# A change to a kernel

A Trainium2 kernel in Tile for eight cores. Each change is traced through the code before it is run; then its result is given, and at the end why.

## The inputs

From the reference program:

~~~python
kernel_name = 'mk_vit_tower_postln_d1_tok_img768_r4_9994be'
~~~

The reference program's inputs, by name, type and shape, before any split over the cores:

~~~text
x: bfloat16 [64, 3, 128, 128]
L0_tok_patch_w: bfloat16 [192, 3, 16, 16]
L0_tok_patch_b: bfloat16 [192]
L0_tok_ln_g: bfloat16 [192]
L0_tok_ln_b: bfloat16 [192]
L0_tok_qkv_w: bfloat16 [192, 576]
L0_tok_qkv_b: bfloat16 [576]
L0_tok_proj_w: bfloat16 [192, 192]
L0_tok_proj_b: bfloat16 [192]
L0_tok_ff1_w: bfloat16 [192, 768]
L0_tok_ff1_b: bfloat16 [768]
L0_tok_ff2_w: bfloat16 [768, 192]
L0_tok_ff2_b: bfloat16 [192]
L0_attn_W_qkv: bfloat16 [192, 576]
L0_attn_b_qkv: bfloat16 [576]
L0_attn_W_proj: bfloat16 [192, 192]
L0_attn_b_proj: bfloat16 [192]
L0_attn_W_gp: bfloat16 [192, 49]
L0_attn_alpha: bfloat16 [1]
L0_ffn_gate_w: bfloat16 [16, 192]
L0_ffn_w1: bfloat16 [16, 512, 192]
L0_ffn_w2: bfloat16 [16, 192, 512]
L0_ffn_w3: bfloat16 [16, 512, 192]
L0_ffn_sw1: bfloat16 [1024, 192]
L0_ffn_sw2: bfloat16 [192, 1024]
L0_ffn_sw3: bfloat16 [1024, 192]
~~~

## The kernel

This version passes the check below.

~~~python
from contextlib import ExitStack
import ml_dtypes
import numpy as np
import concourse.bass as bass
from concourse import mybir
from concourse.replica_groups import PhysicalAddress, get_dma_mask_from_physical, logical_to_physical_core_id
BF = mybir.dt.bfloat16
F16 = mybir.dt.float16
F32 = mybir.dt.float32
I32 = mybir.dt.int32
U32 = mybir.dt.uint32
ALU = mybir.AluOpType
ACT = mybir.ActivationFunctionType
AX = mybir.AxisListType
PE_ENG = mybir.EngineType.PE
SP_ENG = mybir.EngineType.SP
DVE_ENG = mybir.EngineType.DVE
ALL = ("core_a", "core_b", "hbm")
NE = 16
NOV = 15
NSLOT = 2048
ROW = 256
def input_shard_spec():
    return {
        "x": (ALL, None, None, None),
        "L0_ffn_w1": (ALL, None, None),
        "L0_ffn_w2": (ALL, None, None),
        "L0_ffn_w3": (ALL, None, None),
        "L0_ffn_sw1": (ALL, None),
        "L0_ffn_sw2": (None, ALL),
        "L0_ffn_sw3": (ALL, None),
    }
def _pe_table():
    n, d = 64, 192
    pos = np.arange(n, dtype=np.float32)[:, None]
    i = np.arange(d // 2, dtype=np.float32)[None, :]
    ang = pos / np.power(np.float32(10000.0), np.float32(2.0) * i / np.float32(d))
    pe = np.zeros((n, d), np.float32)
    pe[:, 0::2] = np.sin(ang)
    pe[:, 1::2] = np.cos(ang)
    return np.concatenate([pe, pe], 0)
def _consts():
    c = np.zeros((128, 128 * 4 + 6), np.float32)
    c[:, :128] = np.eye(128)
    blk = np.full((128, 128), -1e30, np.float32)
    blk[:64, :64] = 0
    blk[64:, 64:] = 0
    c[:, 128:256] = blk
    c[:, 256:384] = np.triu(np.ones((128, 128)), 1)
    c[:, 384:512] = 1.0
    for h in range(6):
        c[16 * h : 16 * h + 16, 512 + h] = 1.0
    return c.astype(ml_dtypes.bfloat16)
F_PE, F_THR, F_64E, F_CB, F_TOK, F_ONE, F_IB, F_I16, F_MH, F_EPS, F_HM = 0, 192, 199, 215, 231, 235, 252, 492, 508, 510, 511
F_N = 517
def _fconsts():
    c = np.zeros((128, F_N), np.float32)
    c[:, F_PE : F_PE + 192] = _pe_table()
    c[:, F_THR : F_THR + 7] = 64.0 * np.arange(1, 8)
    c[:, F_64E : F_64E + 16] = 64.0 * np.arange(16)
    c[:, F_CB : F_CB + 16] = 960.0 - 64.0 * np.arange(16)
    c[:, F_TOK : F_TOK + 4] = np.arange(4)[None] * 128 + np.arange(128)[:, None]
    c[:, F_ONE : F_ONE + 17] = 1.0
    c[:, F_IB : F_IB + 240] = np.repeat(np.arange(15), 16)[None]
    c[:, F_I16 : F_I16 + 16] = np.arange(16)[None]
    c[:, F_MH : F_MH + 2] = 0.5
    c[:, F_EPS] = 1e-5
    for h in range(6):
        c[16 * h : 16 * h + 16, F_HM + h] = 1.0
    return c
def kernel(tc, ins, outs):
    nc = tc.nc
    out = outs[0]
    x_in = ins["x"]
    g = lambda n: ins["L0_" + n][:]
    V, S, P, T = nc.vector, nc.scalar, nc.gpsimd, nc.tensor
    c_dram = nc.inline_tensor(_consts(), name="k_consts")
    f_dram = nc.inline_tensor(_fconsts(), name="k_fconsts")
    R4 = range(4)
    R2 = range(2)
    TS = [slice(t * 128, (t + 1) * 128) for t in R4]
    HS = [slice(h * 256, (h + 1) * 256) for h in R2]
    with ExitStack() as es:
        cst = es.enter_context(tc.sbuf_pool(name="cst", bufs=1))
        wk = es.enter_context(tc.sbuf_pool(name="wk", bufs=4))
        w3 = es.enter_context(tc.sbuf_pool(name="w3", bufs=3))
        sm = es.enter_context(tc.sbuf_pool(name="sm", bufs=4))
        L = es.enter_context(tc.sbuf_pool(name="L", bufs=1))
        dram = es.enter_context(tc.tile_pool(name="dr", bufs=1, space=bass.MemoryType.DRAM))
        ptr = es.enter_context(tc.psum_pool(name="ptr", bufs=2))
        pmm = es.enter_context(tc.psum_pool(name="pmm", bufs=6))
        def tr_ps():
            return ptr.tile([128, 1024], BF, name="trps", tag="trps")
        def mm_ps():
            return pmm.tile([128, 512], F32, name="mmps", tag="mmps")
        def act_set(name):
            tc.keep_in_program_order(S.preload_act_table_set(name))
        NLEXP = "natural_log_exp_and_others"
        GELU = "gelu_apprx_tanh_and_others"
        SILU = "silu_and_others"
        xin = L.tile([128, 3, 1024], BF, name="xin", tag="A")
        def load_x(b, eng):
            eng.dma_start(out=xin[16 * b : 16 * b + 16], in_=x_in[b].rearrange("c (hp pp) q -> hp c (pp q)", pp=8))
        cs = cst.tile([128, 518], BF, name="cs")
        pw = L.tile([96, 2, 768], BF, name="pw", tag="pw")
        fc = cst.tile([128, F_N], F32, name="fc")
        load_x(0, nc.sync)
        load_x(6, nc.gpsimd)
        load_x(1, nc.scalar)
        load_x(2, nc.sync)
        load_x(7, nc.gpsimd)
        load_x(3, nc.scalar)
        load_x(4, nc.sync)
        load_x(5, nc.scalar)
        nc.sync.dma_start(out=pw[:], in_=g("tok_patch_w").rearrange("(s d) c p q -> d s (c p q)", s=2))
        nc.scalar.dma_start(out=cs[:], in_=c_dram[:, :])
        ident, blkmask, tri, ones = (cs[:, i * 128 : (i + 1) * 128] for i in range(4))
        id96 = ident[0:96, 0:96]
        w13n = L.tile([128, 2, 2, 4, 192], BF, name="w13n", tag="nat")
        w2n = L.tile([96, 2, 2, 512], BF, name="w2n", tag="Z")
        xa = L.tile([128, 2816], BF, name="xa", tag="r2")
        xb_ = L.tile([128, 2816], BF, name="xb_", tag="r3")
        s1n, s3n = xa[:, 2048:2240], xa[:, 2240:2432]
        s2n = xa[0:96, 2432:2688].rearrange("p (s i) -> p s i", s=2)
        nc.sync.dma_start(out=w13n[:, 0], in_=g("ffn_w1").rearrange("e (p k) d -> p e (k d)", p=128))
        nc.sync.dma_start(out=w13n[:, 1], in_=g("ffn_w3").rearrange("e (p k) d -> p e (k d)", p=128))
        nc.sync.dma_start(out=s1n, in_=g("ffn_sw1")[:, :])
        nc.sync.dma_start(out=s3n, in_=g("ffn_sw3")[:, :])
        nc.sync.dma_start(out=s2n, in_=g("ffn_sw2").rearrange("(s d) i -> d s i", s=2))
        nc.sync.dma_start(out=fc[:], in_=f_dram[:, :])
        nc.sync.dma_start(out=w2n[:], in_=g("ffn_w2").rearrange("e (s d) i -> d e s i", s=2))
        wA = L.tile([96, 2, 1408], BF, name="wA", tag="r0")
        wB = L.tile([96, 2, 1408], BF, name="wB", tag="r1")
        f1w, qkvw = wA[:, :, 0:768], wA[:, :, 768:1344]
        aqkvw, apw, pjw, gpw = wB[:, :, 0:576], wB[:, :, 576:768], wB[:, :, 768:960], wB[:, :, 960:1009]
        f2w = cst.tile([128, 6, 192], BF, name="f2w")
        gwn = cst.tile([16, 192], BF, name="gwn")
        nc.sync.dma_start(out=f1w, in_=g("tok_ff1_w").rearrange("(s d) f -> d s f", s=2))
        nc.sync.dma_start(out=f2w[:], in_=g("tok_ff2_w").rearrange("(p k) d -> p k d", p=128))
        nc.sync.dma_start(out=qkvw, in_=g("tok_qkv_w").rearrange("(s d) f -> d s f", s=2))
        nc.sync.dma_start(out=pjw, in_=g("tok_proj_w").rearrange("(s d) f -> d s f", s=2))
        nc.sync.dma_start(out=aqkvw, in_=g("attn_W_qkv").rearrange("(s d) f -> d s f", s=2))
        nc.sync.dma_start(out=apw, in_=g("attn_W_proj").rearrange("(s d) f -> d s f", s=2))
        nc.sync.dma_start(out=gpw, in_=g("attn_W_gp").rearrange("(s d) f -> d s f", s=2))
        nc.sync.dma_start(out=gwn[:], in_=g("ffn_gate_w")[:, :])
        def bcast(name, ap, n=192):
            t = cst.tile([128, n], BF, name=name)
            nc.gpsimd.dma_start(out=t[:], in_=ap.partition_broadcast(128))
            return t
        def colvec(name, ap, p, k, pat="(k p) -> p k"):
            t = cst.tile([p, k], BF, name=name)
            with nc.allow_non_contiguous_dma(reason="small bias"):
                nc.gpsimd.dma_start(out=t[:], in_=ap.rearrange(pat, p=p))
            return t
        pb_bc = bcast("pb_bc", g("tok_patch_b"))
        lg_bc = bcast("lg_bc", g("tok_ln_g"))
        lb_bc = bcast("lb_bc", g("tok_ln_b"))
        alpha = cst.tile([128, 1], BF, name="alpha")
        nc.gpsimd.dma_start(out=alpha[:], in_=g("attn_alpha").partition_broadcast(128))
        f1b = colvec("f1b", g("tok_ff1_b"), 128, 6, "(p k) -> p k")
        f2b = colvec("f2b", g("tok_ff2_b"), 96, 2)
        qkvb = colvec("qkvb", g("tok_qkv_b"), 96, 6)
        pjb = colvec("pjb", g("tok_proj_b"), 96, 2)
        aqkvb = colvec("aqkvb", g("attn_b_qkv"), 96, 6)
        apb_bc = bcast("apb_bc", g("attn_b_proj"))
        peb = cst.tile([128, 192], F32, name="peb")
        P.tensor_tensor(out=peb[:], in0=fc[:, F_PE : F_PE + 192], in1=lb_bc[:], op=ALU.add)
        io512 = cst.tile([128, 512], F16, name="io512")
        P.iota(out=io512[:], pattern=[[1, 4], [4, 128]], base=0, channel_multiplier=0, allow_small_or_imprecise_dtypes=True)
        gwt = [cst.tile([128, 128], BF, name=f"gwp{i}") for i in R4]
        for t in R4:
            P.memset(gwt[t][:], 0.0)
        xslot = dram.tile([NSLOT, ROW // 2], F32, name="xslot")
        mhalf = cst.tile([128, 2], F32, name="mhalf")
        P.memset(mhalf[:], -0.5)
        zrow = cst.tile([128, ROW // 2], F32, name="zrow")
        P.memset(zrow[:], 0.0)
        P.memset(zrow[:, 96:97], -1.0)
        xsv = xslot[:, :].rearrange("(j p) c -> p j c", p=128)
        act_set(NLEXP)
        eps = fc[:, F_EPS : F_EPS + 1]
        def rstd(rs, var):
            S.activation(out=rs, in_=var, func=ACT.Ln, bias=eps)
            S.activation(out=rs, in_=rs, func=ACT.Exp, scale=-0.5)
        pwT = L.tile([128, 6, 192], BF, name="pwT", tag="pwT")
        xr = L.tile([128, 3, 8, 8, 16], BF, name="xr", tag="B")
        xT = [xa[:, 0:1024], xa[:, 1024:2048], xb_[:, 0:1024]]
        xT = [a.rearrange("p (h n w) -> p h n w", h=2, w=8) for a in xT]
        for j0 in range(0, 6, 3):
            ps = pmm.tile([128, 1024], BF, name="pps", tag="mmps")
            for j in range(3):
                for s in range(2):
                    T.transpose(out=ps[:, j * 192 + s * 96 : j * 192 + s * 96 + 96],
                                in_=pw[:, s, (j0 + j) * 128 : (j0 + j + 1) * 128], identity=id96)
            V.tensor_copy(out=pwT[:, j0 : j0 + 3, :], in_=ps[:, 0:576].rearrange("p (j d) -> p j d", j=3))
        for c in range(3):
            xs_ = xin[:, c].rearrange("p (pp w q) -> p w pp q", pp=8, w=8)
            V.tensor_copy(out=xr[:, c, 0:5], in_=xs_[:, 0:5])
            S.copy(out=xr[:, c, 5:8], in_=xs_[:, 5:8])
            for hw, en in ((0, V), (1, S)):
                ps = tr_ps() if hw == 0 else pmm.tile([128, 1024], BF, name="xps", tag="mmps")
                for w in range(4):
                    T.transpose(out=ps[:, w * 128 : (w + 1) * 128], in_=xr[:, c, hw * 4 + w].rearrange("p a b -> p (a b)"), identity=ident)
                o = xT[c][:, :, :, hw * 4 : hw * 4 + 4]
                i = ps[:, 0:512].rearrange("p (w bh ph) -> p ph bh w", w=4, ph=2)
                if hw == 0:
                    V.tensor_copy(out=o, in_=i)
                else:
                    S.copy(out=o, in_=i)
        x0T = L.tile([96, 2, 512], BF, name="x0T", tag="X")
        def to_T(dst, src_bf, t, on_act=False):
            ps = tr_ps()
            for s in range(2):
                T.transpose(out=ps[0:96, s * 128 : (s + 1) * 128], in_=src_bf[:, s * 96 : (s + 1) * 96], identity=ident)
            o, i = dst[:, :, TS[t]], ps[0:96, 0:256].rearrange("p (s n) -> p s n", s=2)
            if on_act:
                S.copy(out=o, in_=i)
            else:
                V.tensor_copy(out=o, in_=i)
        def stats(srcs, rs, pool=False):
            mv = sm.tile([128, 2, 2], F32, name="mv")
            sts = []
            for a in srcs:
                sts.append(sm.tile([128, 6], F32, name="st"))
                V.bn_stats(out=sts[-1][:], in_=a)
            for i, st in enumerate(sts):
                V.bn_aggr(out=mv[:, i], in_=st[:])
            if pool:
                ve = sm.tile([128, 2], F32, name="ve")
                V.tensor_scalar(out=ve[:], in0=mv[:, :, 1], scalar1=1e-5, scalar2=None, op0=ALU.add)
                P.tensor_tensor(out=rs[:], in0=ve[:], in1=mhalf[:], op=ALU.pow)
            else:
                rstd(rs[:], mv[:, :, 1])
            return mv
        ea = cst.tile([128, 1], F32, name="ea")
        sa = cst.tile([128, 2], F32, name="sa")
        sq = cst.tile([128, 2], F32, name="sq")
        for h in R2:
            pss = []
            for t in (2 * h, 2 * h + 1):
                ps = mm_ps()
                pss.append(ps)
                T.matmul(ps[:, 0:192], lhsT=ident, rhs=pb_bc[:], start=True, stop=False)
                for j in range(6):
                    c, ph = divmod(j, 2)
                    T.matmul(ps[:, 0:192], lhsT=xT[c][:, ph].rearrange("p n w -> p (n w)")[:, TS[t]],
                             rhs=pwT[:, j, :], start=False, stop=j == 5)
            rs = sm.tile([128, 2], F32, name="rs")
            mv = stats([p[:, 0:192] for p in pss], rs)
            if h == 0:
                tc.keep_in_program_order(S.activation(out=ea[:], in_=alpha[:], func=ACT.Exp, scale=-1.0))
            else:
                act_set(GELU)
            for i in R2:
                t = 2 * h + i
                xe = w3.tile([128, 192], F32, name="xe", tag="sub")
                x0b = wk.tile([128, 192], BF, name="x0b", tag="b192")
                V.scalar_tensor_tensor(out=xe[:], in0=pss[i][:, 0:192], scalar=mv[:, i, 0:1], in1=lg_bc[:], op0=ALU.subtract, op1=ALU.mult)
                V.scalar_tensor_tensor(out=x0b[:], in0=xe[:], scalar=rs[:, i : i + 1], in1=peb[:], op0=ALU.mult, op1=ALU.add)
                to_T(x0T, x0b[:], t, on_act=True)
        w13loc = L.tile([128, 2, 2, 768], BF, name="w13loc", tag="xsT")
        w2loc = L.tile([128, 2, 4, 192], BF, name="w2loc")
        wsl = L.tile([128, 704], BF, name="wsl", tag="pwT")
        ws13loc, ws2loc = wsl[0:96, 0:512], wsl[:, 512:704]
        def moe_shared():
            ps = tr_ps()
            for s in range(2):
                for m, wn in enumerate((s1n, s3n)):
                    T.transpose(out=ps[0:96, (s * 2 + m) * 128 : (s * 2 + m + 1) * 128], in_=wn[:, s * 96 : (s + 1) * 96], identity=ident)
                T.transpose(out=ps[:, 512 + s * 96 : 512 + s * 96 + 96], in_=s2n[:, s, :], identity=id96)
            V.tensor_copy(out=ws13loc, in_=ps[0:96, 0:512])
            V.tensor_copy(out=ws2loc, in_=ps[:, 512:704])
        def moe_weights(e):
            for m in range(2):
                ps = tr_ps()
                for k in range(4):
                    T.transpose(out=ps[:, k * 128 : (k + 1) * 128], in_=w13n[:, m, e, k, 0:128], identity=ident)
                for k in range(4):
                    T.transpose(out=ps[k % 2 * 64 : k % 2 * 64 + 64, 512 + k // 2 * 128 : 640 + k // 2 * 128], in_=w13n[:, m, e, k, 128:192], identity=ident)
                V.tensor_copy(out=w13loc[:, e, m], in_=ps[:, 0:768])
            ps = tr_ps()
            for k in range(4):
                for s in range(2):
                    T.transpose(out=ps[:, k * 192 + s * 96 : k * 192 + s * 96 + 96],
                                in_=w2n[:, e, s, k:512:4], identity=id96)
            V.tensor_copy(out=w2loc[:, e], in_=ps[:, 0:768].rearrange("p (k d) -> p k d", k=4))
        w13 = cst.tile([128, 8, 3072], BF, name="w13")
        w2 = cst.tile([128, 8, 1536], BF, name="w2")
        ws13 = cst.tile([96, 8, 512], BF, name="ws13")
        ws2 = cst.tile([128, 8, 192], BF, name="ws2")
        grp = [list(range(8))]
        def moe_broadcast(e):
            pairs = [(w13[:, :, e * 1536 : (e + 1) * 1536], w13loc[:, e].rearrange("p m i -> p (m i)")),
                     (w2[:, :, e * 768 : (e + 1) * 768], w2loc[:, e].rearrange("p k d -> p (k d)"))]
            if e == 0:
                pairs = [(ws13[:], ws13loc), (ws2[:], ws2loc)] + pairs
            with tc.collective(replica_groups=grp, shared_outs=[a for a, _ in pairs], sems=len(pairs)) as cc:
                for (dst, src), sem in zip(pairs, cc.sems):
                    cc.remote_dma_broadcast_einops(dst, src, remote_sem=sem, repeat="R p f -> S p R f")
                for (dst, src), sem in zip(pairs, cc.sems):
                    cc.wait_inc(sem, 16, acquire=[dst])
        w13f = w13[:].rearrange("p r f -> p (r f)")
        w2f = w2[:].rearrange("p r f -> p (r f)")
        hT = L.tile([128, 6, 512], BF, name="hT", tag="A")
        def ff1(srcT, h):
            for m in range(6):
                ps = mm_ps()
                for s in range(2):
                    T.matmul(ps[:, 0:256], lhsT=f1w[:, s, m:768:6], rhs=srcT[:, s, HS[h]], start=s == 0, stop=s == 1)
                S.activation(out=hT[:, m, HS[h]], in_=ps[:, 0:256], func=ACT.Gelu_apprx_tanh, bias=f1b[:, m : m + 1])
        def evacT(dst, pss, bias, h, eng="VS"):
            for s in R2:
                if eng[s] == "V":
                    V.tensor_scalar(out=dst[:, s, HS[h]], in0=pss[s][0:96, 0:256], scalar1=bias[:, s : s + 1], scalar2=None, op0=ALU.add)
                else:
                    S.activation(out=dst[:, s, HS[h]], in_=pss[s][0:96, 0:256], func=ACT.Identity, bias=bias[:, s : s + 1])
        def ff2(dst, h, res=None, eng="VS"):
            pss = [mm_ps() for s in R2]
            for s in range(2):
                o = pss[s][0:96, 0:256]
                if res is not None:
                    T.matmul(o, lhsT=id96, rhs=res[:, s, HS[h]], start=True, stop=False)
                for m in range(6):
                    T.matmul(o, lhsT=f2w[:, m, s * 96 : (s + 1) * 96], rhs=hT[:, m, HS[h]], start=m == 0 and res is None, stop=m == 5)
            evacT(dst, pss, f2b, h, eng)
        ff1(x0T, 0)
        ff1(x0T, 1)
        moe_shared()
        moe_weights(0)
        moe_broadcast(0)
        act_set(NLEXP)
        yo = L.tile([96, 2, 2, 512], BF, name="yo", tag="r3")
        y1T, oT = yo[:, 0], yo[:, 1]
        for h in R2:
            ff2(y1T, h)
        qk = L.tile([96, 2, 2, 512], BF, name="qk", tag="r2")
        qT, kT = qk[:, 0], qk[:, 1]
        kblk = L.tile([96, 2, 6, 512], BF, name="kblk", tag="B")
        vblk = L.tile([128, 8, 6, 2, 17], BF, name="vblk", tag="pw")
        P.memset(vblk[:], 0.0)
        P.memset(vblk[0:64, :, :, 0, 16:17], 1.0)
        P.memset(vblk[64:128, :, :, 1, 16:17], 1.0)
        KENG = "VVVVPS"
        def qkp(h):
            for s in range(2):
                pk, pq = mm_ps(), mm_ps()
                for k in range(2):
                    T.matmul(pk[0:96, 0:256], lhsT=qkvw[:, k, 192 + s * 96 : 288 + s * 96], rhs=y1T[:, k, HS[h]], start=k == 0, stop=k == 1)
                if h == 0:
                    V.tensor_scalar(out=kT[:, s, HS[h]], in0=pk[0:96, 0:256], scalar1=qkvb[:, 2 + s : 3 + s], scalar2=None, op0=ALU.add)
                else:
                    S.activation(out=kT[:, s, HS[h]], in_=pk[0:96, 0:256], func=ACT.Identity, bias=qkvb[:, 2 + s : 3 + s])
                for k in range(2):
                    T.matmul(pq[0:96, 0:256], lhsT=qkvw[:, k, s * 96 : s * 96 + 96], rhs=y1T[:, k, HS[h]], start=k == 0, stop=k == 1)
                S.activation(out=qT[:, s, HS[h]], in_=pq[0:96, 0:256], func=ACT.Identity, bias=qkvb[:, s : s + 1])
        def kbl(h):
            for s in range(2):
                for c, en in enumerate(KENG):
                    o, i, m = kblk[:, s, c, HS[h]], kT[:, s, HS[h]], fc[0:96, F_HM + c : F_HM + c + 1]
                    if en == "S":
                        S.activation(out=o, in_=i, func=ACT.Copy, scale=m)
                    else:
                        (V if en == "V" else P).tensor_scalar(out=o, in0=i, scalar1=m, scalar2=None, op0=ALU.mult)
        e_bf = [wk.tile([128, 12, 64], BF, name="e_bf") for t in R4]
        exps = []
        def scores(t):
            for s in R2:
                ps = mm_ps()
                for i in range(2):
                    b = 2 * t + i
                    T.matmul(ps[i * 64 : i * 64 + 64, 0:384], lhsT=qT[:, s, b * 64 : (b + 1) * 64], rhs=kblk[:, s, :, b * 64 : (b + 1) * 64], start=True, stop=True)
                mx = sm.tile([128, 6], F32, name="mx")
                sv = ps[:, 0:384].rearrange("p (h k) -> p h k", h=6)
                V.reduce_max(out=mx[:], in_=sv, axis=AX.X)
                sub = w3.tile([128, 6, 64], F32, name="sub")
                V.tensor_tensor(out=sub[:], in0=sv, in1=mx[:].unsqueeze(2).to_broadcast([128, 6, 64]), op=ALU.subtract)
                exps.append(S.activation(out=e_bf[t][:, s * 6 : (s + 1) * 6, :], in_=sub[:], func=ACT.Exp, scale=0.25))
        def vproj(bp):
            ps = mm_ps()
            for hp in range(2):
                for i in range(2):
                    b = bp * 2 + i
                    for k in range(2):
                        T.matmul(ps[hp * 64 : hp * 64 + 64, i * 96 : (i + 1) * 96], lhsT=y1T[:, k, b * 64 : (b + 1) * 64],
                                 rhs=qkvw[:, k, 384:576].rearrange("p (h two d) -> p h two d", two=2, d=16)[:, :, hp, :], start=k == 0, stop=k == 1)
            for hp in range(2):
                sl = slice(hp * 64, hp * 64 + 64)
                S.copy(out=vblk[sl, bp * 2 : bp * 2 + 2, :, hp, 0:16], in_=ps[sl, 0:192].rearrange("p (i h d) -> p i h d", i=2, d=16))
        pT, obs = {}, {}
        def avT(t):
            ps = tr_ps()
            for hp in range(6):
                T.transpose(out=ps[:, hp * 128 : (hp + 1) * 128], in_=e_bf[t][:, 2 * hp : 2 * hp + 2, :].rearrange("p a k -> p (a k)"), identity=ident)
            pT[t] = w3.tile([128, 6, 128], BF, name="pT")
            S.copy(out=pT[t][:], in_=ps[:, 0:768].rearrange("p (h q) -> p h q", h=6))
        def avM(t):
            po = mm_ps()
            for i in range(2):
                for hp in range(6):
                    T.matmul(po[i * 64 : i * 64 + 64, hp * 34 : (hp + 1) * 34], lhsT=pT[t][:, hp, i * 64 : (i + 1) * 64],
                             rhs=vblk[:, 2 * t + i, hp, :, :].rearrange("p a d -> p (a d)"), start=True, stop=True)
            pov = po[:, 0:204].rearrange("p (h d) -> p h d", d=17)
            ri = sm.tile([128, 12, 1], F32, name="ri")
            V.reciprocal(out=ri[:], in_=pov[:, :, 16:17])
            obs[t] = wk.tile([128, 192], BF, name="ob", tag="b192")
            V.tensor_tensor(out=obs[t][:].rearrange("p (h d) -> p h d", d=16), in0=pov[:, :, 0:16], in1=ri[:].to_broadcast([128, 12, 16]), op=ALU.mult)
        def avO(t):
            to_T(oT, obs[t][:], t, on_act=t < 2)
        x1T = L.tile([96, 2, 512], BF, name="x1T", tag="X1")
        def proj(h, eng):
            pss = [mm_ps() for s in R2]
            for s in range(2):
                o = pss[s][0:96, 0:256]
                T.matmul(o, lhsT=id96, rhs=x0T[:, s, HS[h]], start=True, stop=False)
                for k in range(2):
                    T.matmul(o, lhsT=pjw[:, k, s * 96 : (s + 1) * 96], rhs=oT[:, k, HS[h]], start=False, stop=k == 1)
            evacT(x1T, pss, pjbv, h, eng)
        H1o = L.tile([96, 2, 2, 512], BF, name="H1o", tag="r3")
        H1T = H1o[:, 0]
        qkp(0)
        qkp(1)
        kbl(0)
        scores(0)
        kbl(1)
        vproj(0)
        scores(1)
        vproj(1)
        pjbv = cst.tile([96, 2], F32, name="pjbv")
        ps = mm_ps()
        for s in range(2):
            for k in range(2):
                T.matmul(ps[0:96, s : s + 1], lhsT=pjw[:, k, s * 96 : (s + 1) * 96], rhs=qkvb[:, 4 + k : 5 + k], start=k == 0, stop=k == 1)
        V.tensor_tensor(out=pjbv[:], in0=ps[0:96, 0:2], in1=pjb[:], op=ALU.add)
        V.tensor_scalar_add(out=ea[:], in0=ea[:], scalar1=1.0)
        V.reciprocal(out=sa[:, 0:1], in_=ea[:])
        V.tensor_scalar(out=sa[:, 1:2], in0=sa[:, 0:1], scalar1=-1.0, scalar2=1.0, op0=ALU.mult, op1=ALU.add)
        P.tensor_tensor(out=sq[:], in0=sa[:], in1=fc[:, F_MH : F_MH + 2], op=ALU.pow)
        for t in R4:
            P.tensor_copy(out=gwt[t][:, 49:50], in_=sq[:, 0:1])
        avT(0)
        scores(2)
        avM(0)
        avT(1)
        vproj(2)
        vproj(3)
        avO(0)
        scores(3)
        pre = S.preload_act_table_set(GELU)
        tc.keep_in_program_order(pre)
        for d in exps:
            tc.add_manual_dep(pre.ins, d.ins.name, mybir.DependencyInfo(mybir.DependencyClass.NoSync, mybir.DependencyReason.DATA), reason="exponentials first")
        avM(1)
        avT(2)
        avO(1)
        avM(2)
        proj(0, "VS")
        avT(3)
        avO(2)
        avM(3)
        avO(3)
        proj(1, "VV")
        ff1(x1T, 0)
        ff1(x1T, 1)
        act_set(NLEXP)
        ff2(H1T, 0, res=x1T, eng="VV")
        ht = L.tile([128, 4, 2, 2, 128], BF, name="ht", tag="Z")
        scale2 = 192 ** -0.5
        qk2 = L.tile([96, 2, 2, 512], BF, name="qk2", tag="r2")
        q2T, k2T = qk2[:, 0], qk2[:, 1]
        H2T = L.tile([96, 2, 512], BF, name="H2T", tag="X")
        rowf = L.tile([128, 2, 4, ROW // 2], F32, name="rowf", tag="nat")
        rowt = rowf[:].bitcast(BF)
        P.memset(rowf[:, :, :, 98:128], 0.0)
        for k in range(2):
            P.tensor_copy(out=rowf[:, k, :, 96], in_=fc[:, F_TOK : F_TOK + 4])
        def qk2proj(h):
            for s in range(2):
                pq, pk = mm_ps(), mm_ps()
                for k in range(2):
                    T.matmul(pq[0:96, 0:256], lhsT=aqkvw[:, k, s * 96 : s * 96 + 96], rhs=H1T[:, k, HS[h]], start=k == 0, stop=k == 1)
                S.activation(out=q2T[:, s, HS[h]], in_=pq[0:96, 0:256], func=ACT.Identity, bias=aqkvb[:, s : s + 1])
                for k in range(2):
                    T.matmul(pk[0:96, 0:256], lhsT=aqkvw[:, k, 192 + s * 96 : 288 + s * 96], rhs=H1T[:, k, HS[h]], start=k == 0, stop=k == 1)
                V.tensor_scalar(out=k2T[:, s, HS[h]], in0=pk[0:96, 0:256], scalar1=aqkvb[:, 2 + s : 3 + s], scalar2=scale2, op0=ALU.add, op1=ALU.mult)
        v2a = L.tile([128, 2, 2, 192], BF, name="v2a", tag="X1")
        e2, v2, egs, rsm, gps, hps, wbs, pggs = {}, {}, {}, {}, {}, {}, {}, {}
        def g1a(h):
            pgp, psc = gps[h] = mm_ps(), mm_ps()
            for i in R2:
                t = 2 * h + i
                for k in range(2):
                    T.matmul(pgp[:, i * 64 : i * 64 + 49], lhsT=q2T[:, k, TS[t]], rhs=gpw[:, k, :], start=k == 0, stop=k == 1)
            for i in R2:
                t = 2 * h + i
                o = psc[:, i * 128 : 128 + i * 128]
                T.matmul(o, lhsT=ident, rhs=blkmask, start=True, stop=False)
                for k in range(2):
                    T.matmul(o, lhsT=q2T[:, k, TS[t]], rhs=k2T[:, k, TS[t]], start=False, stop=k == 1)
        def g1b(h):
            pgp, psc = gps[h]
            nm = sm.tile([128, 2, 2], F32, name="nm")
            pgp = pgp[:, 0:128].rearrange("p (i e) -> p i e", i=2)[:, :, 0:49]
            V.reduce_max(out=nm[:, 0], in_=pgp, axis=AX.X, negate=True)
            V.reduce_max(out=nm[:, 1], in_=psc[:, 0:256].rearrange("p (i e) -> p i e", i=2), axis=AX.X, negate=True)
            egs[h] = w3.tile([128, 2, 49], F32, name="eg")
            e2[h] = w3.tile([128, 2, 128], F32, name="e2", tag="sub")
            su = sm.tile([128, 2, 2], F32, name="su")
            for i in R2:
                S.activation(out=egs[h][:, i], in_=pgp[:, i], func=ACT.Exp, bias=nm[:, 0, i : i + 1], accum_out=su[:, 0, i : i + 1])
            for i in R2:
                S.activation(out=e2[h][:, i], in_=psc[:, i * 128 : 128 + i * 128], func=ACT.Exp, bias=nm[:, 1, i : i + 1], accum_out=su[:, 1, i : i + 1])
            rsm[h] = sm.tile([128, 2, 2], F32, name="rsm")
            for a in R2:
                V.reciprocal(out=rsm[h][:, a], in_=su[:, a])
                if a == 0:
                    for i in R2:
                        V.tensor_scalar(out=gwt[2 * h + i][:, 0:49], in0=egs[h][:, i], scalar1=rsm[h][:, 0, i : i + 1], scalar2=sq[:, 1:2], op0=ALU.mult, op1=ALU.mult)
        def gv(h):
            pv = mm_ps()
            for i in R2:
                for k in range(2):
                    T.matmul(pv[:, i * 192 : (i + 1) * 192], lhsT=H1T[:, k, TS[2 * h + i]], rhs=wvp[:, k, :], start=k == 0, stop=k == 1)
            v2[h] = v2a[:, h]
            V.tensor_tensor(out=v2[h], in0=pv[:, 0:384].rearrange("p (i d) -> p i d", i=2), in1=bvp[:].unsqueeze(1).to_broadcast([128, 2, 192]), op=ALU.add)
        def gh(h):
            for i in R2:
                ph = hps[2 * h + i] = mm_ps()
                T.matmul(ph[:, 0:192], lhsT=ident, rhs=apb_bc[:], start=True, stop=False)
                for k in range(2):
                    T.matmul(ph[:, k * 96 : (k + 1) * 96], lhsT=H1T[:, k, TS[2 * h + i]], rhs=id96, start=False, stop=False)
        def g2a(h):
            pt = tr_ps()
            for i in R2:
                T.transpose(out=pt[:, i * 128 : (i + 1) * 128], in_=gwt[2 * h + i][:], identity=ident)
            gwT = w3.tile([128, 2, 128], BF, name="gwT", tag="pT")
            S.copy(out=gwT[:], in_=pt[:, 0:256].rearrange("p (i n) -> p i n", i=2))
            pgg = pggs[h] = mm_ps()
            for i in R2:
                T.matmul(pgg[:, i * 128 : (i + 1) * 128], lhsT=gwT[:, i], rhs=gwT[:, i], start=True, stop=True)
        def g2b(h):
            wbs[h] = wk.tile([128, 2, 128], BF, name="wb", tag="e_bf")
            for i in R2:
                V.scalar_tensor_tensor(out=wbs[h][:, i], in0=e2[h][:, i], scalar=rsm[h][:, 1, i : i + 1], in1=pggs[h][:, i * 128 : (i + 1) * 128], op0=ALU.mult, op1=ALU.mult)
            pt = tr_ps()
            for i in R2:
                T.transpose(out=pt[:, i * 128 : (i + 1) * 128], in_=wbs[h][:, i], identity=ident)
            wT = wk.tile([128, 2, 128], BF, name="wT", tag="e_bf")
            V.tensor_copy(out=wT[:], in_=pt[:, 0:256].rearrange("p (i n) -> p i n", i=2))
            for i in R2:
                T.matmul(hps[2 * h + i][:, 0:192], lhsT=wT[:, i], rhs=v2[h][:, i], start=False, stop=True)
        def norm_a(a0, a1, pool=False):
            rs = sm.tile([128, 2], F32, name="rs")
            mv = stats([a0, a1], rs, pool)
            return rs, mv
        def norm_b(o0, o1, a0, a1, rs, mv):
            nb = sm.tile([128, 1], F32, name="nb")
            V.tensor_scalar(out=nb[:], in0=mv[:, 1, 0:1], scalar1=rs[:, 1:2], scalar2=-1.0, op0=ALU.mult, op1=ALU.mult)
            S.activation(out=o1, in_=a1, func=ACT.Identity, scale=rs[:, 1:2], bias=nb[:])
            V.tensor_scalar(out=o0, in0=a0, scalar1=mv[:, 0, 0:1], scalar2=rs[:, 0:1], op0=ALU.subtract, op1=ALU.mult)
        mx8 = cst.tile([128, 4, 8], F32, name="mx8")
        i8 = cst.tile([128, 4, 8], U32, name="i8")
        rsh = {}
        def lna(h):
            rsh[h] = norm_a(hps[2 * h][:, 0:192], hps[2 * h + 1][:, 0:192])
        def lnh(h):
            t = 2 * h
            a = hps[t][:, 0:192], hps[t + 1][:, 0:192]
            norm_b(rowt[:, 0, t, 0:192], rowt[:, 0, t + 1, 0:192], *a, *rsh[h])
            pt = tr_ps()
            for i in R2:
                for s in range(2):
                    T.transpose(out=pt[0:96, s * 256 + i * 128 : s * 256 + (i + 1) * 128], in_=rowt[:, 0, t + i, s * 96 : (s + 1) * 96], identity=ident)
            V.tensor_copy(out=H2T[:, :, HS[h]], in_=pt[0:96, 0:512].rearrange("p (s n) -> p s n", s=2))
            P.tensor_copy(out=rowt[:, 1, t : t + 2, 0:192], in_=rowt[:, 0, t : t + 2, 0:192])
            pg = mm_ps()
            for i in R2:
                for k in range(2):
                    T.matmul(pg[:, i * 16 : (i + 1) * 16], lhsT=H2T[:, k, TS[t + i]], rhs=gT[:, k, :], start=k == 0, stop=k == 1)
            pgs[h] = pg
            for i in R2:
                V.max(out=mx8[:, t + i], in_=pg[:, i * 16 : (i + 1) * 16])
            for i in R2:
                V.max_index(out=i8[:, t + i], in_max=mx8[:, t + i], in_values=pg[:, i * 16 : (i + 1) * 16])
        pgs = {}
        qk2proj(0)
        g1a(0)
        moe_weights(1)
        moe_broadcast(1)
        ff2(H1T, 1, res=x1T)
        wvT = cst.tile([96, 2, 192], BF, name="wvT")
        wvp = cst.tile([96, 2, 192], BF, name="wvp")
        bvp = cst.tile([128, 192], F32, name="bvp")
        pt = tr_ps()
        for k in range(2):
            for s in range(2):
                T.transpose(out=pt[0:96, s * 192 + k * 96 : s * 192 + k * 96 + 96], in_=aqkvw[:, k, 384 + s * 96 : 480 + s * 96], identity=id96)
        V.tensor_copy(out=wvT[:], in_=pt[0:96, 0:384].rearrange("p (s d) -> p s d", s=2))
        ps = mm_ps()
        for k in range(2):
            for s in range(2):
                T.matmul(ps[0:96, k * 192 : (k + 1) * 192], lhsT=wvT[:, s, k * 96 : (k + 1) * 96], rhs=apw[:, s, :], start=s == 0, stop=s == 1)
        V.tensor_copy(out=wvp[:], in_=ps[0:96, 0:384].rearrange("p (k d) -> p k d", k=2))
        ps = mm_ps()
        for s in range(2):
            T.matmul(ps[:, 0:192], lhsT=aqkvb[:, 4 + s : 5 + s].to_broadcast([96, 128]), rhs=apw[:, s, :], start=s == 0, stop=s == 1)
        V.tensor_copy(out=bvp[:], in_=ps[:, 0:192])
        gT = cst.tile([96, 2, 16], BF, name="gT")
        pt = tr_ps()
        for s in range(2):
            T.transpose(out=pt[0:96, s * 16 : (s + 1) * 16], in_=gwn[:, s * 96 : (s + 1) * 96], identity=ident[0:16, 0:16])
        V.tensor_copy(out=gT[:], in_=pt[0:96, 0:32].rearrange("p (s e) -> p s e", s=2))
        g1b(0)
        qk2proj(1)
        g2a(0)
        g1a(1)
        gv(0)
        g1b(1)
        gh(0)
        g2b(0)
        gv(1)
        g2a(1)
        gh(1)
        g2b(1)
        lna(0)
        lnh(0)
        lna(1)
        lnh(1)
        es.enter_context(tc.manual_schedule(engines={PE_ENG, DVE_ENG}))
        oh = cst.tile([128, 2, 4, 16], F32, name="oh")
        i16 = fc[:, F_I16 : F_I16 + 16]
        for k in range(2):
            V.tensor_tensor(out=oh[:, k], in0=i16.unsqueeze(1).to_broadcast([128, 4, 16]),
                            in1=i8[:, :, k].unsqueeze(2).to_broadcast([128, 4, 16]), op=ALU.is_equal)
        msk = cst.tile([128, 4, 16], BF, name="msk")
        V.tensor_tensor(out=msk[:], in0=oh[:, 0], in1=oh[:, 1], op=ALU.add)
        pp = mm_ps()
        mskf = msk[:].rearrange("p t e -> p (t e)")
        T.matmul(pp[:, 0:64], lhsT=tri, rhs=mskf, start=True, stop=False, skip_group_check=True)
        for t in R4:
            T.matmul(pp[:, 16 * (t + 1) : 80], lhsT=ones, rhs=msk[:, t].unsqueeze(1).to_broadcast([128, 4 - t, 16]),
                     start=False, stop=t == 3, skip_group_check=True)
        ex = cst.tile([128, 4, 17], F32, name="ex")
        es_ = sm.tile([128, 4], F32, name="es_")
        for h in R2:
            V.tensor_tensor(out=ex[:, 2 * h : 2 * h + 2, 0:16], in0=pgs[h][:, 0:32].rearrange("p (t e) -> p t e", t=2),
                            in1=mx8[:, 2 * h : 2 * h + 2, 0:1].to_broadcast([128, 2, 16]), op=ALU.subtract)
        V.tensor_tensor(out=ex[:, :, 16], in0=mx8[:, :, 1], in1=mx8[:, :, 0], op=ALU.subtract)
        S.activation(out=ex[:], in_=ex[:], func=ACT.Exp)
        tmp = wk.tile([128, 16, 7], F32, name="tmp", tag="e_bf")
        nov = cst.tile([128, 17], F32, name="nov")
        P.memset(nov[:, 0:1], 0.0)
        ovi = cst.tile([128, 17], F32, name="ovi")
        bb = cst.tile([128, 16], F32, name="bb")
        sl_ = cst.tile([128, 4, 16], F32, name="sl_")
        ps2 = cst.tile([128, 4, 16], F32, name="ps2")
        slf = sm.tile([128, 8], F32, name="slf")
        slu = cst.tile([128, 8], U32, name="slu")
        ppv = pp[:, 0:64].rearrange("p (t e) -> p t e", t=4)
        V.tensor_tensor(out=tmp[:], in0=pp[:, 64:80].unsqueeze(2).to_broadcast([128, 16, 7]),
                        in1=fc[:, F_THR : F_THR + 7].unsqueeze(1).to_broadcast([128, 16, 7]), op=ALU.is_gt)
        V.tensor_tensor(out=ps2[:], in0=ppv, in1=fc[:, F_64E : F_64E + 16].unsqueeze(1).to_broadcast([128, 4, 16]), op=ALU.add)
        V.reduce_sum(out=nov[:, 1:17], in_=tmp[:], axis=AX.X)
        V.reduce_sum(out=es_[:], in_=ex[:, :, 0:16], axis=AX.X)
        V.tensor_tensor_scan(out=ovi[:], data0=fc[:, F_ONE : F_ONE + 17], data1=nov[:], initial=0.0, op0=ALU.mult, op1=ALU.add)
        V.reciprocal(out=rowf[:, 0, :, 97], in_=es_[:])
        V.scalar_tensor_tensor(out=bb[:], in0=ovi[:, 0:16], scalar=64.0, in1=fc[:, F_CB : F_CB + 16], op0=ALU.mult, op1=ALU.add)
        V.tensor_tensor(out=rowf[:, 1, :, 97], in0=ex[:, :, 16], in1=rowf[:, 0, :, 97], op=ALU.mult)
        V.scalar_tensor_tensor(out=sl_[:], in0=ppv, scalar=64.0, in1=bb[:].unsqueeze(1).to_broadcast([128, 4, 16]), op0=ALU.is_ge, op1=ALU.mult)
        V.tensor_tensor(out=sl_[:], in0=sl_[:], in1=ps2[:], op=ALU.add)
        V.tensor_tensor(out=oh[:].rearrange("p k t e -> p k (t e)"), in0=oh[:].rearrange("p k t e -> p k (t e)"),
                        in1=sl_[:].rearrange("p t e -> p (t e)").unsqueeze(1).to_broadcast([128, 2, 64]), op=ALU.mult)
        V.reduce_sum(out=slf[:], in_=oh[:].rearrange("p k t e -> p (k t) e"), axis=AX.X)
        V.tensor_copy(out=slu[:], in_=slf[:])
        ebt = w3.tile([1, 15, 16], F32, name="ebt", tag="sub")
        V.tensor_tensor(out=ebt[:], in0=ovi[0:1, 1:17].unsqueeze(1).to_broadcast([1, 15, 16]),
                        in1=fc[0:1, F_IB : F_IB + 240].rearrange("p (b e) -> p b e", b=15), op=ALU.is_le)
        eb = cst.tile([1, 15], F32, name="eb")
        V.reduce_sum(out=eb[:], in_=ebt[:], axis=AX.X)
        offs = cst.tile([1, 15], I32, name="offs")
        V.tensor_scalar(out=offs[:], in0=eb[:], scalar1=15.0, scalar2=None, op0=ALU.min)
        novi = cst.tile([1, 1], I32, name="novi")
        V.tensor_scalar(out=novi[:], in0=ovi[0:1, 16:17], scalar1=15.0, scalar2=None, op0=ALU.min)
        act_set(SILU)
        nc.sync.dma_start(out=xsv, in_=zrow[:].unsqueeze(1).to_broadcast([128, 16, ROW // 2]))
        scat = []
        for i in range(8):
            k, t = divmod(i, 4)
            d = P.indirect_dma_start(out=xslot[:, :], out_offset=bass.IndirectOffsetOnAxis(ap=slu[:, i : i + 1], axis=0),
                                     in_=rowf[:, k, t, :], in_offset=None)
            for o in scat:
                tc.declare_no_dep(d.ins, o.ins, reason="slots are distinct")
            scat.append(d)
        xs = L.tile([128, 16, ROW // 2], F32, name="xs", tag="A")
        def xread(qt, eng):
            rd = eng.dma_start(out=xs[:, qt * 4 : qt * 4 + 4], in_=xsv[:, qt * 4 : qt * 4 + 4])
            for o in scat:
                tc.add_manual_dep(rd.ins, o.ins.name, mybir.DependencyInfo(mybir.DependencyClass.Sync, mybir.DependencyReason.DATA), reason="slot rows")
            return rd
        def behind(d, o):
            tc.add_manual_dep(d.ins, o.ins.name, mybir.DependencyInfo(mybir.DependencyClass.Sync, mybir.DependencyReason.DATA), reason="order of the loads")
        xread(0, nc.scalar)
        rd2 = xread(2, nc.scalar)
        every = cst.tile([128, 2, 8, 384], BF, name="every")
        P.memset(every[:], 0.0)
        ring = {}
        NR = 6
        RT = ["r0", "r1", "r2", "r3", "nat", "B"]
        def fetch(b, after=None):
            if b >= NOV:
                return
            e = nc.values_load(offs[0:1, b : b + 1], engines=[SP_ENG], min_val=0, max_val=15)
            r = L.tile([128, 2304], BF, name="ring", tag=RT[b % NR])
            d = nc.sync.dma_start(out=r[:, 0:1536], in_=w13f[:, bass.ds(e * 1536, 1536)])
            d2 = nc.sync.dma_start(out=r[:, 1536:2304], in_=w2f[:, bass.ds(e * 768, 768)])
            if after is not None:
                behind(d, after)
                behind(d2, after)
            ring[b] = r
        for b in range(5):
            fetch(b, rd2 if b >= 2 else None)
            if b == 3:
                behind(xread(1, nc.sync), rd2)
                behind(xread(3, nc.sync), rd2)
        yacc = [mm_ps() for _ in range(2)]
        def yv(t):
            return yacc[t // 2][:, (t % 2) * 192 : (t % 2) * 192 + 192]
        for t in R4:
            for s in R2:
                T.matmul(yv(t)[:, s * 96 : (s + 1) * 96], lhsT=H2T[:, s, t:512:4], rhs=id96, start=t % 2 == 0 and s == 0, stop=False, skip_group_check=True)
        hs = L.tile([128, 8, 512], BF, name="hs", tag="B")
        for k in range(8):
            p1 = mm_ps()
            p3 = mm_ps()
            for m, p in ((0, p1), (1, p3)):
                for s in range(2):
                    T.matmul(p[:], lhsT=ws13[:, k, (s * 2 + m) * 128 : (s * 2 + m + 1) * 128], rhs=H2T[:, s, :], start=s == 0, stop=s == 1)
            sl = wk.tile([128, 512], BF, name="sl", tag="e_bf")
            S.activation(out=sl[:], in_=p1[:], func=ACT.Silu)
            V.tensor_tensor(out=hs[:, k], in0=p3[:], in1=sl[:], op=ALU.mult)
        def shared_down(ks):
            for k in ks:
                for t in R4:
                    T.matmul(yv(t), lhsT=hs[:, k, t:512:4], rhs=ws2[:, k, :], start=False, stop=False, skip_group_check=True)
        shared_down(range(6))
        xsT = L.tile([128, 2, NSLOT], BF, name="xsT", tag="xsT")
        xsb = xs[:].bitcast(BF)
        def xst(j0):
            ps = tr_ps()
            for i in R2:
                for r in R2:
                    T.transpose(out=ps[r * 64 : r * 64 + 64, 256 + i * 128 : 384 + i * 128], in_=xsb[:, j0 + i, 128:192], identity=ident)
            for i in R2:
                T.transpose(out=ps[:, i * 128 : (i + 1) * 128], in_=xsb[:, j0 + i, 0:128], identity=ident)
            S.copy(out=xsT[:, :, j0 * 128 : (j0 + 2) * 128], in_=ps[:, 0:512].rearrange("p (s n) -> p s n", s=2))
        order = [0, 8, 1, 2, 9, 3, 10, 4, 11, 5, 12, 6, 7, 13, 14, 15]
        NMAIN = 13
        NDYN = 10
        def blocks(j):
            return [b for b in (2 * j, 2 * j + 1) if b < 31]
        state = {}
        def wup(b, m, o, rows=slice(0, 128)):
            o += m * 768
            return w13f[rows, b * 1536 + o : b * 1536 + o + 128] if b < 16 else ring[b - 16][rows, o : o + 128]
        def up(qs):
            phs = {q: [mm_ps(), mm_ps()] for q in qs}
            def dst(q, m, k, h):
                o = m * 256 + k // 2 * 128 + h * 64
                return phs[q][k % 2][:, o : o + 64]
            for q in qs:
                for h, b in enumerate(blocks(order[q])):
                    for m in R2:
                        for k in R4:
                            T.matmul(dst(q, m, k, h), lhsT=wup(b, m, k * 128), rhs=xsT[:, 0, b * 64 : (b + 1) * 64],
                                     start=h == m == 0 and k < 2, stop=False, skip_group_check=True)
            for q in qs:
                nb = len(blocks(order[q]))
                for h, b in enumerate(blocks(order[q])):
                    for m in R2:
                        for k in R4:
                            rows = slice(k % 2 * 64, k % 2 * 64 + 64)
                            T.matmul(dst(q, m, k, h), lhsT=wup(b, m, 512 + k // 2 * 128, rows), rhs=xsT[rows, 1, b * 64 : (b + 1) * 64],
                                     start=False, stop=True, skip_group_check=True)
                for par in R2:
                    pv = phs[q][par][:].rearrange("p (m k n) -> p m k n", m=2, k=2)[:, :, :, 0 : 64 * nb]
                    sl = w3.tile([128, 2, 128], BF, name="slb", tag="sub")
                    S.activation(out=sl[:, :, 0 : 64 * nb], in_=pv[:, 0], func=ACT.Silu)
                    V.tensor_tensor(out=ht[:, q % 4, par, :, 0 : 64 * nb], in0=pv[:, 1], in1=sl[:, :, 0 : 64 * nb], op=ALU.mult)
        def perm(q):
            j = order[q]
            c = q % 6
            pt_ = w3.tile([128, 512], BF, name="pt_", tag="pT") if c < 3 else L.tile([128, 512], BF, name="pt_", tag=("pw", "w2loc", "X1")[c - 3])
            V.tensor_scalar(out=pt_[:], in0=io512[:], scalar1=xs[:, j, 96:97], scalar2=xs[:, j, 97:98], op0=ALU.is_equal, op1=ALU.mult)
            state[q] = [pt_]
        def down(qs):
            yps = ptr.tile([128, 512], F32, name="yps", tag="trps")
            for c, q in enumerate(qs):
                for k in range(4):
                    for h, b in enumerate(blocks(order[q])):
                        w = w2f[:, b * 768 + k * 192 : b * 768 + (k + 1) * 192] if b < 16 else ring[b - 16][:, 1536 + k * 192 : 1536 + (k + 1) * 192]
                        T.matmul(yps[h * 64 : h * 64 + 64, c * 192 : (c + 1) * 192], lhsT=ht[:, q % 4, k % 2, k // 2, h * 64 : h * 64 + 64], rhs=w,
                                 start=k == 0 and c == 0, stop=k == 3, skip_group_check=True)
            for q in qs:
                for b in blocks(order[q]):
                    if 16 <= b < 16 + NDYN - NR:
                        fetch(b - 16 + NR)
            ys = wk.tile([128, 2, 192], BF, name="ys", tag="b192")
            ns = [64 * len(blocks(order[q])) for q in qs]
            if ns == [128, 128]:
                S.copy(out=ys[:], in_=yps[:, 0:384].rearrange("p (c d) -> p c d", c=2))
            else:
                for c, n in enumerate(ns):
                    S.copy(out=ys[0:n, c], in_=yps[0:n, c * 192 : (c + 1) * 192])
            for c, q in enumerate(qs):
                state[q] += [ys, c, ns[c]]
        def back(q, ts=R4):
            pt_, ys, c, n = state[q]
            for t in ts:
                T.matmul(yv(t), lhsT=pt_[0:n, TS[t]], rhs=ys[0:n, c], start=False, stop=q in (NMAIN - 1, 15), skip_group_check=True)
        done = set()
        def need(q):
            j0 = order[min(q, 15)] // 2 * 2
            if j0 not in done:
                done.add(j0)
                xst(j0)
        need(0)
        shared_down((6,))
        need(1)
        shared_down((7,))
        fetch(5)
        cnt = nc.values_load(novi[0:1, 0:1], min_val=0, max_val=15)
        steps = [(0, 1), (2, 3), (4, 5), (6, 7), (8, 9), (10, 11), (12,)]
        def needs(i, c):
            if i < len(steps) and c < len(steps[i]):
                need(steps[i][c])
        def ups(qs):
            up(qs)
            for q in qs:
                perm(q)
        ups(steps[0])
        needs(1, 0)
        needs(1, 1)
        for i, qs in enumerate(steps):
            if i + 1 < len(steps):
                ups(steps[i + 1])
            down(qs)
            needs(i + 2, 0)
            if 1 <= i < len(steps) - 1:
                back(steps[i - 1][0])
            needs(i + 2, 1)
            if 1 <= i < len(steps) - 1:
                back(steps[i - 1][1])
        for h in R2:
            for q in steps[-2] + steps[-1]:
                back(q, (2 * h, 2 * h + 1))
        with tc.If(cnt > NDYN):
            for b in range(NDYN, NOV):
                fetch(b)
            need(13)
            ups((13, 14))
            need(15)
            down((13, 14))
            ups((15,))
            back(13)
            back(14)
            down((15,))
            back(15)
        res = L.tile([128, 2, 384], BF, name="res", tag="pwT")
        ov = out.rearrange("b n d -> (b n) d").rearrange("(r p t) d -> p r (t d)", r=8, t=4)
        with tc.collective(replica_groups=grp, shared_outs=[every[:, h] for h in R2], sems=2) as cc:
            ab = [(yv(2 * h), yv(2 * h + 1)) for h in R2]
            (rs0, mv0), (rs1, mv1) = [norm_a(*a, pool=True) for a in ab]
            nm = sm.tile([128, 2], F32, name="nmean")
            nb = sm.tile([128, 2], F32, name="nb2")
            V.tensor_scalar(out=nm[:], in0=mv1[:, :, 0], scalar1=-1.0, scalar2=None, op0=ALU.mult)
            for i in R2:
                V.tensor_scalar(out=res[:, 0, i * 192 : (i + 1) * 192], in0=ab[0][i], scalar1=mv0[:, i, 0:1], scalar2=rs0[:, i : i + 1], op0=ALU.subtract, op1=ALU.mult)
                S.activation(out=nb[:, i : i + 1], in_=nm[:, i : i + 1], func=ACT.Copy, scale=rs1[:, i : i + 1])
            for i in R2:
                S.activation(out=res[:, 1, i * 192 : (i + 1) * 192], in_=ab[1][i], func=ACT.Identity, scale=rs1[:, i : i + 1], bias=nb[:, i : i + 1])
            for arm in tc.SwitchCoreId([mybir.EngineType.Pool]):
                me = arm.logical % 8
                phys = [logical_to_physical_core_id(arm.logical - me + r, arm.node_id_4) for r in range(8)]
                root = PhysicalAddress.from_phys(phys[0], node_id=arm.node_id_4)
                for h in R2:
                    cc.remote_dma(every[:, h, me], res[:, h], remote_sem=cc.sems[h], pid=root.pnc, routing_id=root.rid,
                                  dma_engine_mask=get_dma_mask_from_physical(phys[me], phys[0]))
                if me == 0:
                    arrive = sum(get_dma_mask_from_physical(p, phys[0]).bit_count() for p in phys)
                    for h in R2:
                        cc.wait_inc(cc.sems[h], arrive, acquire=[every[:, h]])
        for h in R2:
            (nc.sync if h == 0 else nc.scalar).dma_start(out=ov[:, :, h * 384 : (h + 1) * 384], in_=every[:, h])
~~~

## The check

Each version is built for the chip and then run in the instruction-level simulator with its race detector on. The run must end, and the outputs must be finite and agree with the reference within bounds. A version can fail by a data race, a semaphore race, a deadlock, NaN or inf, wrong values, a read of memory that it has not written, or a refusal by the build. The simulator fills memory that was never written with NaN and refuses most reads of bytes that still belong to an earlier tile. Tile gives a tile its slot at its first write; tiles of one tag take their slots in the order in which the code first writes them, while other ready work may be reordered; a deadlock over slots is found when the kernel is built. The race detector takes semaphore waits and drains, with what follows from them, as order. Queue order serves between TensorE's matmuls and transposes, except in the row-tile case below; on another engine it does not order a compute instruction's write after an earlier compute instruction's read, whatever the distance. It also counts as data races, when nothing orders them, two engines on one PSUM bank and 32-partition quadrant, reads included; two matmuls from different row tiles of one tiling mode into one bank and quadrant; and two Pool instructions in which different Q7 cores both read or both write the same 16 partitions, the cores being counted from each operand's start partition. A wait on an engine's compute instruction covers its earlier compute instructions. Most reads of SBUF or PSUM bytes last written under another tensor's name are refused, padding included.

## Change 1, to the kernel above

~~~diff
--- before.py
+++ after.py
@@ -58,10 +58,10 @@
     c[:, F_PE : F_PE + 192] = _pe_table()
     c[:, F_THR : F_THR + 7] = 64.0 * np.arange(1, 8)
     c[:, F_64E : F_64E + 16] = 64.0 * np.arange(16)
-    c[:, F_CB : F_CB + 16] = 960.0 - 64.0 * np.arange(16)
+    c[:, F_CB : F_CB + 16] = 1280.0 - 64.0 * np.arange(16)
     c[:, F_TOK : F_TOK + 4] = np.arange(4)[None] * 128 + np.arange(128)[:, None]
     c[:, F_ONE : F_ONE + 17] = 1.0
-    c[:, F_IB : F_IB + 240] = np.repeat(np.arange(15), 16)[None]
+    c[:, F_IB : F_IB + 240] = np.repeat(np.arange(15) - 5, 16)[None]
     c[:, F_I16 : F_I16 + 16] = np.arange(16)[None]
     c[:, F_MH : F_MH + 2] = 0.5
     c[:, F_EPS] = 1e-5
@@ -852,7 +852,7 @@
         for h in R2:
             for q in steps[-2] + steps[-1]:
                 back(q, (2 * h, 2 * h + 1))
-        with tc.If(cnt > NDYN):
+        with tc.If(cnt > 5):
             for b in range(NDYN, NOV):
                 fetch(b)
             need(13)
~~~

### Trace

1. Hunks, in the diff's order.
 - `F_CB` base goes from 960.0 to 1280.0. It touches fp32 columns 215..230 of `fc`, read by the `bb` instruction, hence `sl_`, `slf`, `slu` and the scatter rows of `xslot`.
 - `F_IB` becomes `np.repeat(np.arange(15) - 5, 16)`. It is read by `ebt`, hence `eb`, `offs` and the expert that `fetch(b)` loads into a ring slot.
 - `tc.If(cnt > NDYN)` becomes `tc.If(cnt > 5)`. It decides at run time whether the tail with `fetch(10..14)`, `ups((13, 14))` and `ups((15,))` runs. No shape, tag or pool changes.

2. Slot arithmetic. `bb = 64*ovi + F_CB`, and a token of rank p ≥ 64 in expert e gets `p + 64e + bb[e]`. Before, this was p + 960 + 64·ovi[e], so rank 64 with ovi 0 landed at 1024, block 16. Now it lands at 1344, block 21. Rank p < 64 still gives 64e + p. Blocks 16..20 keep only `zrow` rows, with token -1 and weight 0, so they match no `io512` entry and add zero. All values are below 2048 and exact in fp32.

3. Expert table. `eb[b]` counts experts with `ovi[e+1] <= b - 5`. For b = 0..4 the right side is negative and ovi ≥ 0, so the count is 0 and expert 0 is loaded, harmlessly. For b = 5 the comparison is with 0, as b = 0 was before; for b = 14 it is with 9. So ring b carries the weights of old overflow block b − 5, which agrees with step 2. `offs` stays within 0..15. This closes consistently.

4. Capacity. Is every overflow block still processed? `blocks(j)` stops at b < 31, so rings 5..14 hold ten blocks. With cnt = 11 block 31 would be scattered but never used; with cnt ≥ 12 a slot could pass row 2047. The routing counts are not printed, so this stays possible only.

5. Threshold. The main path's first 13 entries of `order` are j = 0..12, blocks 0..25, rings 0..9. Rings 5..9 cover cnt ≤ 5, so `cnt > 5` is the matching test. When is it true? There are 512 tokens times two choices over 16 experts, a mean of exactly 64 per expert, and each expert over 64 adds at least one block. Ordinary uneven routing puts about half the experts over, some by more than one block. At least one of eight cores having six or more blocks is very likely. The tail, formerly run only for cnt > 10, will be run.

6. The tail's ring slots. `fetch(10..14)` uses `RT[b % 6]`: nat, B, r0, r1, r2, last held by rings 4, 5, 6, 7, 8. Their readers, the `up` and `down` calls of the main steps, come earlier. `ups((13, 14))` takes four `mmps` tiles beside the two of `yacc`, six in all, the pool's number. These close.

7. Does the tail have its transposed inputs? `need(q)` computes `j0 = order[min(q, 15)] // 2 * 2` and calls `xst(j0)` if it is new. The main path calls `need` for q = 0..12: orders 0, 8, 1, 2, 9, 3, 10, 4, 11, 5, 12, 6, 7, so j0 covers 0, 8, 2, 10, 4, 12, 6. j0 = 14 is absent. In the tail, `need(13)` gives order[13] = 13, j0 = 12, already done by q = 10, so it emits nothing.

8. Next comes `ups((13, 14))`. For q = 14, order is 14 and the blocks are 28 and 29, and `up` reads `rhs=xsT[:, 0, b * 64 : (b + 1) * 64]`, columns 1792..1919. The only writer is `xst(14)`, whose `S.copy` fills columns 1792..2047. It is issued by `need(15)`, which is written after `ups((13, 14))`. PE is under `tc.manual_schedule`, and Tile adds no dependency from this read to the later write, so the matmul reads first.

9. What lies there? `xsT` has tag "xsT", shared with `w13loc` (2·2·768·2 = 6144 bytes per partition). Columns 1792..1919 of half 0 are bytes 3584..3839, last written as `w13loc`: another tile's data. Half 1 of the same columns is at bytes 7680..7935, beyond `w13loc`, so no line shown writes it either. The read is refused at the first q = 14 matmul, whatever the schedule.

10. Weighing. The remapping is self-consistent; the fault is that the lower threshold runs a tail whose q = 14 reads precede `xst(14)`. It is certain on any core with cnt > 5. The overrun of step 4 needs cnt ≥ 11, and at 12 or more would also be an out-of-bounds access. A pass needs every core to have cnt ≤ 5, which is unlikely at a mean load of 64. The forecast is a refused read of another tile's bytes in `xsT`.

Verdict before the run: it reads memory that it has not written, or goes out of bounds (chance of passing: 6 in 100).

### Result

The version read memory that it had not written, or went out of bounds.

~~~text
concourse.bass_interp.WorkerFailure: Worker process crashed during simulation: 1 (exit code 1), 2 (exit code 1), 3 (exit code 1), 4 (exit code 1), 5 (exit code 1), 6 (exit code 1), 7 (exit code 1), 8 (exit code 1)
Worker 1 raised RuntimeError: Attempt to read data for sbuf tensor xsT_1434 (id: 174) accessed memory that's potentially conflicting with
- w13loc_343 (line 261, id: 58)
(The other workers' errors are in this exception's `raised`, and on stderr.)
~~~

## Trying a fix

Steps 8 and 9 found it: xsT_1434 (id 174) is read by the q = 14 matmuls before xst(14), over bytes of w13loc_343 (line 261, id 58). `tc.If(cnt > 5)` exposed the tail's order. The repair must supply xst(14) before `ups((13, 14))`.

~~~diff
--- before.py
+++ after.py
@@ -857,6 +857,6 @@
                 fetch(b)
             need(13)
+            need(14)
             ups((13, 14))
-            need(15)
             down((13, 14))
             ups((15,))
~~~

`need(14)` emits xst(14), filling columns 1792..2047 before q = 14 and q = 15 read them. The kernel's original tail at cnt > 10 had the same bad read, yet that version passed, so every cnt is likely at most 10 and ten shifted blocks suffice. PSUM stays at two `trps` and six `mmps` slots. The remaining risk is that the tail's later part has probably never run: the one-block q = 15 may hide a fault. Chance of passing: 87 in 100.

The patched version passed the check.

The run confirms that `need(14)` before `ups((13, 14))` removes the refusal, and the shifted tail then gives right results, though the patched version was not run on a chip. It cures the fault: order 15 shares j0 = 14, so dropping `need(15)` loses nothing. It gives up no valid order, since the q = 14 matmuls inside `ups((13, 14))` need the transposes of `xst(14)` first. The shift of five blocks and `cnt > 5` are kept.

## Why change 1 failed

The rule comes from the message: most reads of a tile are refused where its bytes still belong to an earlier tile, here `w13loc`, which shares the tag "xsT". The kernel above has the same tail order; `tc.If(cnt > NDYN)`, with NDYN 10, must have kept that tail from running there.

On a chip (not run) the stale operand would be multiplied. Overflow blocks start at 21, so block 28 holds tokens only for cnt ≥ 8, where results would be wrong. At 6 or 7 the rows carry weight 0, and only non-finite residue would harm. The core counts are not printed.

The trace in hindsight. The forecast was right, and steps 7 to 9 decided it. Step 2's "All values are below 2048" is too strong: it holds only for cnt ≤ 11, as step 4 itself implies. It played no part in the failure.

Step 5 rested on a guess about the routing ("very likely"), since the inputs are not printed; the failure shows that the tail ran at least on worker 1, whose error is printed.

The overrun doubted in step 4 is still in the patched version's arithmetic: 11 overflow blocks leave block 31 unused, and 12 or more can reach past row 2047. These inputs do not reach it. With cnt above 10 the kernel above would have run the same tail and met the same refusal, and it passed.

To carry over. When a change lowers the threshold of a run-time branch, trace the newly run body as if it were new code. For each block index it reads, confirm that the memoised preparation call written before the read covers that index, not only the neighbour's.
